# A change to a kernel

A Trainium2 kernel in raw Bass for eight cores. Each change is traced through the code before it is run; then its result is given, and at the end why.

## The inputs

From the reference program:

~~~python
kernel_name = 'mk_prb_d1_jaxref_1024_345941'
def setup_inputs(seed: int = 0):
    np.random.seed(seed)
    _w = jnp.asarray
    def _L0_attn_setup():
        import jax, jax.numpy as jnp
        import numpy as np
        from jax import lax
        D_MODEL = 1024
        N_HEADS = 8
        D_HEAD = 64
        D_INNER = N_HEADS * D_HEAD
        B, T = (4, 4096)
        LN_EPS = 1e-05
        NORM_EPS = 1e-12
        key = jax.random.key(seed)
        ks = jax.random.split(key, 6)
        s_proj = (2.0 / (D_MODEL + D_INNER)) ** 0.5
        x = jax.random.normal(ks[0], (B, T, D_MODEL), jnp.float32)
        Wq = jax.random.normal(ks[1], (D_MODEL, D_INNER), jnp.float32) * s_proj
        Wk = jax.random.normal(ks[2], (D_MODEL, D_INNER), jnp.float32) * s_proj
        Wv = jax.random.normal(ks[3], (D_MODEL, D_INNER), jnp.float32) * s_proj
        Wa = jax.random.normal(ks[4], (D_MODEL, D_INNER), jnp.float32) * s_proj
        ba = jnp.full((D_INNER,), 3.0, jnp.float32)
        Wo = jax.random.normal(ks[5], (D_INNER, D_MODEL), jnp.float32) * s_proj
        gamma = jnp.ones((D_MODEL,), jnp.float32)
        beta = jnp.zeros((D_MODEL,), jnp.float32)
        return {'x': x, 'Wq': Wq, 'Wk': Wk, 'Wv': Wv, 'Wa': Wa, 'ba': ba, 'Wo': Wo, 'gamma': gamma, 'beta': beta}
    _L0_attn_in = _L0_attn_setup()
    def _L0_ffn_setup():
        import jax, jax.numpy as jnp
        import numpy as np
        D_IN, D_HID = (1024, 4096)
        def _ternary(key, shape):
            return jax.random.randint(key, shape, -1, 2).astype(jnp.float32)
        def _tlin(x, w, s):
            return jnp.einsum('bsi,oi->bso', x, w) * s
        key = jax.random.key(seed)
        ks = jax.random.split(key, 12)
        inv = lambda fan: 1.0 / np.sqrt(fan).astype(np.float32)
        return {'x': jax.random.normal(ks[0], (4, 2048, D_IN), dtype=jnp.float32), 'w1_w': _ternary(ks[1], (D_HID, D_IN)), 'w1_s': jax.random.uniform(ks[2], (D_HID,), dtype=jnp.float32) * inv(D_IN), 'w2_w': _ternary(ks[3], (D_HID, D_IN)), 'w2_s': jax.random.uniform(ks[4], (D_HID,), dtype=jnp.float32) * inv(D_IN), 'h1_w': _ternary(ks[5], (D_HID, D_HID)), 'h1_s': jax.random.uniform(ks[6], (D_HID,), dtype=jnp.float32) * inv(D_HID), 'h2_w': _ternary(ks[7], (D_HID, D_HID)), 'h2_s': jax.random.uniform(ks[8], (D_HID,), dtype=jnp.float32) * inv(D_HID), 'w3_w': _ternary(ks[9], (D_IN, D_HID)), 'w3_s': jax.random.uniform(ks[10], (D_IN,), dtype=jnp.float32) * inv(D_HID)}
    _L0_ffn_in = _L0_ffn_setup()
    _d = {
        "L0_attn_x": _L0_attn_in["x"],
        "L0_attn_Wq": _L0_attn_in["Wq"],
        "L0_attn_Wk": _L0_attn_in["Wk"],
        "L0_attn_Wv": _L0_attn_in["Wv"],
        "L0_attn_Wa": _L0_attn_in["Wa"],
        "L0_attn_ba": _L0_attn_in["ba"],
        "L0_attn_Wo": _L0_attn_in["Wo"],
        "L0_attn_gamma": _L0_attn_in["gamma"],
        "L0_attn_beta": _L0_attn_in["beta"],
        "L0_ffn_w1_w": _L0_ffn_in["w1_w"],
        "L0_ffn_w1_s": _L0_ffn_in["w1_s"],
        "L0_ffn_w2_w": _L0_ffn_in["w2_w"],
        "L0_ffn_w2_s": _L0_ffn_in["w2_s"],
        "L0_ffn_h1_w": _L0_ffn_in["h1_w"],
        "L0_ffn_h1_s": _L0_ffn_in["h1_s"],
        "L0_ffn_h2_w": _L0_ffn_in["h2_w"],
        "L0_ffn_h2_s": _L0_ffn_in["h2_s"],
        "L0_ffn_w3_w": _L0_ffn_in["w3_w"],
        "L0_ffn_w3_s": _L0_ffn_in["w3_s"],
    }
    _x0 = _d["L0_attn_x"]
    _d["L0_attn_x"] = jax.random.normal(jax.random.fold_in(jax.random.key(seed), 1), (8, 2048, 1024), dtype=_x0.dtype)
    del _x0
    return _d
~~~

## The kernel

This version passes the check below. Parts that the changes do not touch are left out, as marked.

~~~python
import numpy as np
from contextlib import ExitStack
import concourse.bass as bass
import concourse.mybir as mybir
from concourse.bass_utils import run_bass_kernel_spmd
F32 = mybir.dt.float32
BF16 = mybir.dt.bfloat16
AF = mybir.ActivationFunctionType
ALU = mybir.AluOpType
NCORES = 8
D = 1024
DI = 512
DH = 4096
T = 2048
TH = T // 2
NT128 = TH // 128
NTT = TH // 512
NDC = D // 128
NIC = DI // 128
NHC = DH // 128
CHUNK = 128
NCH = TH // CHUNK
LN_EPS = 1e-5
CLAMP = 87.0
N_U = NHC * NTT
N_W = NDC * NTT
NKC = NHC // 2
LAYER_PAIRS = (NHC // 2, NHC // 2, NDC // 2)
LAYER_OFF = (0, NHC // 2, NHC)
N_P = NHC + NDC // 2
N_STEP = 7
AFTER_P1, AFTER_P2, AFTER_P6, AFTER_P5, AFTER_P7, AFTER_P3, AFTER_P4 = range(1, 8)
NSLOT = 8
RA11, RS1, RA21, RA12, RA22 = range(5)
RING_FREE = (AFTER_P6, AFTER_P5, AFTER_P7, AFTER_P3, AFTER_P4)
def ring_index(g, j):
    return 5 * g + 3 * (g // N_P + 1) + j
def slot(g, j):
    return ring_index(g, j) % NSLOT
def u_slot(h, j):
    return ((5 * N_P + 3) * h + j) % NSLOT
SLOT_LOADS = {}
# ... lines 43 to 46 left out
        SLOT_LOADS[_g, _j] = _n[slot(_g, _j)]
AT_INDEX = {ring_index(_g, _j): (_g, _j) for _g in range(2 * N_P) for _j in range(5)}
LAYER_IN = (dict(B11=0, B12=1, B21=2, B22=3, T1=4, T2=5, T3=1, T4=6),
            dict(B11=7, B12=8, B21=9, B22=10, T1=0, T2=2, T3=8, T4=5),
            dict(B11=4, B12=1, B21=3, B22=6, T1=7, T2=9, T3=1, T4=2))
LAYER_OUT = ((7, 8, 9, 10), (4, 1, 3, 6))
PIECES = ((0, 4), (4, 8), (8, 12), (12, 15), (15, 16))
NPC = len(PIECES)
U_ORDER = [i // 2 + NKC * (i % 2) for i in range(NHC)]
A_AT = (2, 4, 22, 24)
K_AT = (6, 8, 26, 28)
Q_AT = (10, 12, 30, 32)
V_AT = 14
SQ_AFTER, TK_AFTER, QK_AFTER = 3, 8, 3
SC_AT = 38
WO_AT = 47
T_AT = (44, 48, 52, 60)
S_AT = 58
SLOTS = N_U
G_INDEX = {}
for _k in range(SLOTS):
    for _p in range(NIC):
        for _name, _at in (("a", A_AT), ("k", K_AT), ("q", Q_AT)):
            if _k in (_at[_p], _at[_p] + 1):
                G_INDEX[_name, _p, _k - _at[_p]] = len(G_INDEX)
# ... lines 72 to 79 left out
N_G = len(G_INDEX)
PROJ = [("a", 0), ("a", 1), ("k", 0), ("k", 1), ("q", 0), ("q", 1),
        ("a", 2), ("a", 3), ("k", 2), ("k", 3), ("q", 2), ("q", 3)]
LN_STATS, LN_SCALE, LN_TURN, LN_BACK, LN_EVERY = 3, 4, 5, 6, 3
CONSTS = (("ban", NIC), ("gam", NDC), ("bet", NDC), ("s1c", NHC), ("s2c", NHC), ("hs1c", NHC),
          ("hs2c", NHC), ("s3c", NDC))
N_CONST = sum(_w for _, _w in CONSTS)
def build_program():
    nc = bass.Bass("TRN2", target_bir_lowering=False, dynamic_dma_scratch_size=8192)
    def din(name, shape):
        return nc.dram_tensor(name, shape, F32, kind="ExternalInput").ap()
# ... lines 91 to 103 left out
    out_d = nc.dram_tensor("out", [D, T], F32, kind="ExternalOutput").ap()
    res_d = nc.dram_tensor("res", [D, T], F32, kind="Internal").ap()
    with ExitStack() as ctx:
        def sem(name):
            return ctx.enter_context(nc.semaphore(name))
        def sems(name, n):
            return [sem(f"{name}{i}") for i in range(n)]
        def ps(name, shape, dt, c):
            return c.enter_context(nc.psum_tensor(name, shape, dt))
# ... lines 113 to 117 left out
        x_ld = sems("x_ld", 8)
# ... lines 119 to 124 left out
        ve_xe = sem("ve_xe")
# ... lines 126 to 130 left out
        pe_gate = sem("pe_gate")
        pe_u = sem("pe_u")
        ac_u = sem("ac_u")
        ve_u = sem("ve_u")
# ... lines 135 to 170 left out
        ve_out = sem("ve_out")
        out_st = sems("out_st", 8)
        top = nc.sbuf_base + (-nc.sbuf_base) % 32
        def sb(name, shape, dt):
            nonlocal top
            size = 4 if dt == F32 else 2
            for n in shape[1:]:
                size *= n
            t = nc.alloc_sbuf_tensor_at(name, shape, dt, offset=top)
            top += size + (-size) % 32
            return t
# ... lines 182 to 191 left out
        ban, gam, bet, s1c, s2c, hs1c, hs2c, s3c = (col[name] for name, _ in CONSTS)
# ... lines 193 to 199 left out
        save = [sb(f"save{i}", [128, 512], F32) for i in range(2)]
# ... lines 201 to 214 left out
        xn = sb("xn", [128, NDC * TH], BF16)
# ... lines 216 to 238 left out
        wv_at = top
        wv = sb("wv", [128, NIC * NDC * 128], BF16)
        top = wv_at
        wo = sb("wo", [128, NIC * D], BF16)
        top = region_at[10]
        xf_t = [sb(f"xf_t{i}", [128, 512], F32) for i in range(8)]
        top = region_at[0]
        res_t = [sb(f"res_t{i}", [128, 512], F32) for i in range(8)]
        with ExitStack() as c:
            pT_xn = [ps(f"pT_xn{i}", [128, 1024], BF16, c) for i in range(3)]
            pT_x2 = [ps(f"pT_x2{i}", [128, 1024], BF16, c) for i in range(3)]
        with ExitStack() as c:
            pu, pG, pH = [], [], []
            for i in range(2):
                pu.append(ps(f"pu{2 * i}", [128, 512], F32, c))
                pG.append(ps(f"pG{i}", [128, 512], F32, c))
                pu.append(ps(f"pu{2 * i + 1}", [128, 512], F32, c))
                pH.append(ps(f"pH{i}", [128, 512], F32, c))
        with ExitStack() as c:
            pTk = [None, None]
# ... lines 259 to 274 left out
        def cols(t, c, ti):
            return t[:, c * TH + ti * 512: c * TH + (ti + 1) * 512]
        def operand(st, name, c0, c1):
            return region[LAYER_IN[st][name]][:, c0 * 512:c1 * 512]
        def u_out(oc, ti):
            name = ("B11", "B12", "B21", "B22")[2 * (oc // NKC) + ti]
            return operand(0, name, oc % NKC, oc % NKC + 1)
        def tile_cols(t, tt):
            return t[:, :].rearrange("q (c t) -> q c t", t=TH)[:, :, tt * 128:(tt + 1) * 128]
        def wait_xn_evicted(e, g):
            if g >= NT128:
                e.wait_ge(ac_xe, g - NT128 // 2 + 1)
            elif g % 2 == 0:
                e.wait_ge(ve_xe, g // 2 + 1)
            else:
                e.wait_ge(ac_xe, g // 2 + 1)
        def wait_xn2_evicted(e, g):
            if g >= NT128:
                e.wait_ge(ac_x2, g - NT128 // 2 + 1)
            elif g % 2 == 0:
                e.wait_ge(ac_x2, g // 2 + 1)
            else:
                e.wait_ge(ve_x2, g // 2 + 1)
        def x_tile(g):
            return x_tm[g][:, :] if g < NT128 else x_tm[NT128 + g % 2][:, :]
        def ln_bank(g):
            return g % 3 if g < NT128 else 3
        def ln_tile_at(h, st, n, step):
            tt, r = divmod(n - step, LN_EVERY)
            return tt if h == 0 and st == 2 and r == 0 and 0 <= tt < NT128 else None
        def proj_loads(h, j):
            return 16 * (len(PROJ) // 2 * h + j // 2 + 1)
        def u_loads(h, i):
            return 16 * (len(range(i % 3, NHC, 3)) * h + i // 3 + 1)
        def sync_program(sp):
            def load_x(h, tt):
                g = NT128 * h + tt
                sp.dma_start(out=x_tile(g), in_=x_d[g * 128:(g + 1) * 128, :]).then_inc(x_ld[tt], 16)
            for tt in range(NT128):
                load_x(0, tt)
                if tt == 1:
                    sp.dma_start(out=cv[:, :], in_=cv_d[:, :]).then_inc(vec_ld, 16)
            for h in range(2):
                t0h = h * TH
                def rows(dram, dc, ti):
                    return dram[dc * 128:(dc + 1) * 128, t0h + ti * 512:t0h + (ti + 1) * 512]
                def load_xf(j):
                    if j == 0:
                        sp.wait_ge(ac_ci, NIC * (h + 1))
                    elif j == 4:
                        sp.wait_ge(pe_o, NCH * (h + 1))
                    elif j >= 8:
                        sp.wait_ge(res_st[j % 8], 16 * (2 * h + j // 8))
                    sp.dma_start(out=xf_t[j % 8][:, :], in_=rows(xf_d, j // NTT, j % NTT)
                                 ).then_inc(xf_ld[j % 8], 16)
                for j in range(8):
                    load_xf(j)
                for j in range(N_W):
                    sp.wait_ge(ve_wo, N_W * h + j + 1)
                    sp.dma_start(out=rows(res_d, j // NTT, j % NTT), in_=xf_t[j % 8][:, :]
                                 ).then_inc(res_st[j % 8], 16)
# ... lines 336 to 339 left out
                def load_res(c):
                    for q in range(4):
                        i = 4 * c + q
                        if i >= 8:
                            sp.wait_ge(out_st[i % 8], 16 * (2 * h + i // 8))
                        sp.dma_start(out=res_t[i % 8][:, :],
                                     in_=rows(res_d, c + LAYER_PAIRS[2] * (q // 2), q % 2)
                                     ).then_inc(rt_ld[i % 8], 16)
                def next_x(tt):
                    if h == 0:
                        if tt >= 2:
                            sp.wait_ge(ve_sc, NT128 + tt - 1)
                        load_x(1, tt)
# ... lines 353 to 358 left out
                for c in range(LAYER_PAIRS[2]):
                    sp.wait_ge(ve_out, N_W * h + 4 * (c + 1))
                    for q in range(4):
                        i = 4 * c + q
                        sp.dma_start(out=rows(out_d, c + LAYER_PAIRS[2] * (q // 2), q % 2),
                                     in_=res_t[i % 8][:, :]).then_inc(out_st[i % 8], 16)
                    if c == 0:
                        next_x(3)
# ... lines 367 to 374 left out
            for i in range(8):
                sp.wait_ge(out_st[i], 16 * 4)
        def gpsimd_program(gp):
            n = 0
            def done(op):
                nonlocal n
                op.then_inc(gp_const, 1)
                n += 1
                gp.wait_ge(gp_const, n)
            def load_u(h, i):
                k = N_U * h + 2 * i
                if i >= 3:
                    gp.wait_ge(pe_u, k - 4)
                gp.dma_start(out=w1b[3 * h + i % 3][:, :], in_=w1_d[U_ORDER[i]].rearrange("p c o -> p (c o)")
                             ).then_inc(u1_ld[i % 3], 16)
                gp.dma_start(out=w2b[3 * h + i % 3][:, :], in_=w2_d[U_ORDER[i]].rearrange("p c o -> p (c o)")
                             ).then_inc(u2_ld[i % 3], 16)
            def load_proj(h, j):
                name, p = PROJ[j]
                if j >= 2:
                    gp.wait_ge(pe_pj, N_G * h + G_INDEX[PROJ[j - 2] + (1,)] + 1)
                gp.dma_start(out=wp[j % 2][:, :], in_=proj_w[name][p].rearrange("q c o -> q (c o)")
                             ).then_inc(wp_ld[j % 2], 16)
            def load_weights(h, st, c, j):
                g = N_P * h + LAYER_OFF[st] + c
                before = ring_index(g, j) - NSLOT
                if before in AT_INDEX:
                    pg, pj = AT_INDEX[before]
                    gp.wait_ge(pe_w, N_STEP * pg + RING_FREE[pj])
                    if pj == RA11:
                        gp.wait_ge(ve_s4, pg + 1)
                elif before >= 0:
                    gp.wait_ge(pe_u, N_U * (h + 1))
                oc = c + (LAYER_PAIRS[st] if j in (RA21, RA22) else 0)
                k0 = NKC if j in (RA12, RA22) else 0
# ... lines 410 to 418 left out
            done(gp.memset(e2[:, :], 0.0))
            for p in range(NIC):
                done(gp.memset(S_bf[p][:, :], 0.0))
            done(gp.affine_select(out=ident_b[:, :], in_=ident_b[:, :], compare_op=ALU.not_equal,
                                  fill=1.0, base=0, pattern=[[-1, 128]], channel_multiplier=1))
            done(gp.affine_select(out=mask2[:, :], in_=mask2[:, :], compare_op=ALU.is_ge,
                                  fill=0.0, base=0, pattern=[[1, 128]], channel_multiplier=-1))
            done(gp.memset(e2[0:64, 0:64], 1.0))
            done(gp.memset(e2[64:128, 64:128], 1.0))
            load_u(0, 1)
            load_u(0, 2)
            for h in range(2):
                if h:
                    gp.wait_ge(pe_w, N_STEP * (N_P * h - 1))
                    load_u(h, 0)
                    load_u(h, 1)
                    load_u(h, 2)
                    gp.wait_ge(pe_w, N_STEP * (N_P * h - 1) + AFTER_P6)
                load_proj(h, 0)
                load_proj(h, 1)
                gp.dma_start(out=wv[:, :], in_=wv_d.rearrange("q c o -> q (c o)")).then_inc(wv_ld, 16)
                for i in range(3, NHC):
                    load_u(h, i)
                    for j in range(2, len(PROJ)):
                        name, p = PROJ[j - 2]
                        if 2 * i - 4 == {"a": A_AT, "k": K_AT, "q": Q_AT}[name][p] + 2:
                            load_proj(h, j)
                    if 2 * i - 4 == V_AT + NT128:
                        gp.wait_ge(pe_pj, N_G * h + G_INDEX["v", NT128 - 1] + 1)
                        gp.dma_start(out=wo[:, :], in_=wo_d.rearrange("q c o -> q (c o)")).then_inc(wo_ld, 16)
                    if i >= NHC - 8 and i % 2 == 0:
                        load_weights(h, 0, 0, (RA11, RA21, RA22, RA12)[(i - NHC + 8) // 2])
                for st in range(3):
                    for c in range(LAYER_PAIRS[st]):
                        for j in (RA11, RA21, RA12, RA22):
                            if st or c:
                                load_weights(h, st, c, j)
        def tensor_program(pe):
            def turn_tile(g):
                b = ln_bank(g)
                pe.wait_ge(ve_ln, g + 1)
                for src, dst, done in ((xn_tile[g % 2], pT_xn[b], pe_tx), (ln2_tile[g % 2], pT_x2[b], pe_t2)):
                    for dc in range(NDC):
                        op = pe.transpose(dst[:, dc * 128:(dc + 1) * 128],
                                          src[:, dc * 128:(dc + 1) * 128], ident_b[:, :])
                    op.then_inc(done, 1)
            def ln():
                for tt in range(NT128):
                    if tt >= 3:
                        wait_xn_evicted(pe, tt - 3)
                        wait_xn2_evicted(pe, tt - 3)
                    turn_tile(tt)
            def turn(h, st, n):
                tt = ln_tile_at(h, st, n, LN_TURN)
                if tt is not None:
                    if tt:
                        wait_xn_evicted(pe, NT128 + tt - 1)
                        wait_xn2_evicted(pe, NT128 + tt - 1)
                    turn_tile(NT128 + tt)
            def gate_and_value(h, k):
                i, ti, K = k // NTT, k % NTT, N_U * h + k
                if k >= 2:
                    pe.wait_ge(ve_u, K - 1)
                for wb, ld, bank, done in ((w1b[3 * h + i % 3], u1_ld[i % 3], pu[2 * (k % 2)], pe_gate),
                                           (w2b[3 * h + i % 3], u2_ld[i % 3], pu[2 * (k % 2) + 1], pe_u)):
                    pe.wait_ge(ld, u_loads(h, i))
                    for ic in range(NDC):
                        op = pe.matmul(bank[:, :], wb[:, ic * 128:(ic + 1) * 128], cols(xn, ic, ti),
                                       start=(ic == 0), stop=(ic == NDC - 1))
                    op.then_inc(done, 1)
            def bank_g(h, idx):
                n = N_G * h + idx
                if idx < 2:
                    if h:
                        pe.wait_ge(ve_out, N_W * h)
                else:
                    pe.wait_ge(ac_pj, n - 1)
                return n % 2
            def slots(h):
                for k in range(SLOTS):
                    gate_and_value(h, k)
                    for j, (name, p) in enumerate(PROJ):
                        at = {"a": A_AT, "k": K_AT, "q": Q_AT}[name][p]
                        if k in (at, at + 1):
                            ti = k - at
                            pe.wait_ge(wp_ld[j % 2], proj_loads(h, j))
                            bank = pG[bank_g(h, G_INDEX[name, p, ti])]
                            for ic in range(NDC):
                                op = pe.matmul(bank[:, :], wp[j % 2][:, ic * 128:(ic + 1) * 128],
# ... lines 508 to 592 left out
            def product(st, g, bank, block, of, start):
                w, b = ring[slot(g, block)], LAYER_IN[st][of]
                for kc in range(NKC):
                    op = pe.matmul(bank[:, :], w[:, kc * 128:(kc + 1) * 128],
                                   region[b][:, kc * 512:(kc + 1) * 512],
                                   start=(start and kc == 0), stop=True, skip_group_check=True)
                op.then_inc(pe_w, 1)
            def loaded(g, block):
                pe.wait_ge(w_ld[slot(g, block)], 16 * SLOT_LOADS[g, block])
            def layers(h):
                for st in range(3):
                    for c in range(LAYER_PAIRS[st]):
                        g = N_P * h + LAYER_OFF[st] + c
                        X, Y, Z = pX[g % 2], pY[g % 2], pZ[g % 2]
                        before = 3 * h + st
                        if c >= 2 and st < 2:
                            pe.wait_ge(ac_g, 4 * (NHC * h + LAYER_OFF[st] + c - 1))
                        elif c >= 2:
                            pe.wait_ge(ve_out, N_W * h + 4 * (c - 1))
                        elif st:
                            pe.wait_ge(ac_g, 4 * (NHC * h + LAYER_OFF[st] + c - 1))
                        elif c == 0:
                            pe.wait_ge(ve_u, N_U * (h + 1) - 1)
                        else:
                            pe.wait_ge(ve_wo, N_W * (h + 1))
                        loaded(g, RA11)
                        product(st, g, X, RA11, "B11", True)
                        turn(h, st, 7 * c)
                        loaded(g, RA12)
                        if st and c == 0:
                            pe.wait_ge(ac_g, 4 * (NHC * h + LAYER_OFF[st]))
                        product(st, g, Y, RA12, "B21", True)
                        turn(h, st, 7 * c + 1)
                        pe.wait_ge(ac_sv, 3 * g + 1)
                        pe.wait_ge(ve_s2, g + 1)
                        pe.wait_ge(ve_t["T2"], NPC * (before + 1))
                        product(st, g, X, RA11, "T2", False)
                        turn(h, st, 7 * c + 2)
                        pe.wait_ge(ve_s1, g + 1)
                        pe.wait_ge(ve_t["T1"], NPC * (before + 1))
                        product(st, g, Z, RS1, "T1", True)
                        turn(h, st, 7 * c + 3)
                        pe.wait_ge(ac_sv, 3 * g + 2)
                        pe.wait_ge(ve_s3, g + 1)
                        pe.wait_ge(ve_t["T3"], NPC * (before + 1))
                        product(st, g, X, RA21, "T3", False)
                        turn(h, st, 7 * c + 4)
                        pe.wait_ge(ac_sv, 3 * g + 3)
                        pe.wait_ge(ve_s4, g + 1)
                        product(st, g, Z, RA12, "B22", False)
                        turn(h, st, 7 * c + 5)
                        pe.wait_ge(ve_c, 3 * g + 2)
                        pe.wait_ge(ve_t["T4"], NPC * (before + 1))
                        loaded(g, RA22)
                        product(st, g, X, RA22, "T4", False)
                        turn(h, st, 7 * c + 6)
            pe.wait_ge(gp_const, 14)
            ln()
            for h in range(2):
                for g in range(NT128 * (h + 1) - 2, NT128 * (h + 1)):
                    wait_xn_evicted(pe, g)
                    wait_xn2_evicted(pe, g)
                if h:
                    pe.wait_ge(ve_out, N_W * h - 4)
                slots(h)
                layers(h)
        def vector_program(ve):
            ch = 0
            def chain(op):
                nonlocal ch
                op.then_inc(ve_ch, 1)
                ch += 1
            def ln_stats(g):
                xt, st_, mv = x_tile(g), stats[g % 3], mvcol[g % 3]
                ve.wait_ge(x_ld[g % NT128], 16 * (g // NT128 + 1))
                if g >= 3:
                    ve.wait_ge(ve_ln, g - 2)
                ve.bn_stats(st_[:, 0:6], xt[:, 0:512])
                chain(ve.bn_stats(st_[:, 6:12], xt[:, 512:1024]))
                ve.wait_ge(ve_ch, ch)
                ve.bn_aggr(mv[:, 0:2], st_[:, 0:12]).then_inc(ve_st, 1)
            def ln_scale(g):
                mv = mvcol[g % 3]
                ve.wait_ge(ac_rs, g + 1)
                if g >= 2:
                    ve.wait_ge(pe_t2, g - 1)
                ve.tensor_scalar(xn_tile[g % 2][:, :], x_tile(g), mv[:, 0:1], mv[:, 3:4],
                                 ALU.subtract, ALU.mult).then_inc(ve_sc, 1)
                ve.wait_ge(ve_sc, g + 1)
                ve.tensor_scalar(ln2_tile[g % 2][:, :], xn_tile[g % 2][:, :], mv[:, 7:8], None,
                                 ALU.mult).then_inc(ve_ln, 1)
            def ln():
                def back(tt):
                    if tt % 2 == 0:
                        ve.wait_ge(pe_tx, tt + 1)
                        ve.tensor_copy(tile_cols(xn, tt), pT_xn[tt % 3][:, :]).then_inc(ve_xe, 1)
                    else:
                        ve.wait_ge(pe_t2, tt + 1)
                        for dc in range(NDC):
                            op = ve.tensor_scalar(xn2[:, dc * TH + tt * 128: dc * TH + (tt + 1) * 128],
                                                  pT_x2[tt % 3][:, dc * 128:(dc + 1) * 128],
                                                  gam[:, dc:dc + 1], bet[:, dc:dc + 1], ALU.mult, ALU.add)
                        op.then_inc(ve_x2, 1)
                ln_stats(0)
                ln_stats(1)
                ve.wait_ge(vec_ld, 16)
                for tt in range(NT128):
                    ln_scale(tt)
                    if tt + 2 < NT128:
                        ln_stats(tt + 2)
                    if tt:
                        back(tt - 1)
                back(NT128 - 1)
            def ln_ahead(h, st, n):
                tt = ln_tile_at(h, st, n, LN_STATS)
                if tt is not None:
                    ln_stats(NT128 + tt)
                tt = ln_tile_at(h, st, n, LN_SCALE)
                if tt is not None:
                    ln_scale(NT128 + tt)
            def slots(h):
                for k in range(SLOTS):
                    for p in range(NIC):
# ... lines 716 to 726 left out
                        if k == K_AT[p] + SQ_AFTER:
                            ve.wait_ge(ac_pj, N_G * h + G_INDEX["k", p, 1] + 1)
                            ve.tensor_tensor(k2[par][:, :], k_sb[par][:, :], k_sb[par][:, :],
                                             ALU.mult).then_inc(ve_k2, 1)
                        if k == K_AT[p] + SQ_AFTER + 3:
                            ve.wait_ge(ac_pj, N_G * h + G_INDEX["sq", p, 1] + 1)
                            ve.tensor_tensor(k_sb[par][:, :], k_sb[par][:, :], rn[par][:, :],
                                             ALU.mult).then_inc(ve_kn, 1)
                            ve.wait_ge(ve_kn, e + 1)
                            ve.wait_ge(ac_ci, e + 1)
                            ve.tensor_tensor(k_sb[par][:, :], k_sb[par][:, :], cinv[par][:, :],
                                             ALU.mult).then_inc(ve_kd, 1)
                        if k == K_AT[p] + SQ_AFTER + 4:
                            ve.wait_ge(ve_kd, e + 1)
                            ve.tensor_tensor(kr[par][:, :].rearrange("q (n c) -> q n c", c=CHUNK),
                                             k_sb[par][:, :].rearrange("q (n c) -> q n c", c=CHUNK),
                                             cend[p][:, :].unsqueeze(2).broadcast_to([128, NCH, CHUNK]),
                                             ALU.mult).then_inc(ve_kr, 1)
                        if k == Q_AT[p] + QK_AFTER:
                            ve.wait_ge(ac_pj, N_G * h + G_INDEX["q", p, 1] + 1)
                            ve.tensor_tensor(q_sb[p][:, :], q_sb[p][:, :], ktm[p][:, :],
                                             ALU.mult).then_inc(ve_qd, 1)
                        half = k - Q_AT[p] - QK_AFTER - 1
                        if half in (0, 1):
# ... lines 751 to 768 left out
                    for j in range(2 * (k - WO_AT - 1), 2 * (k - WO_AT - 1) + 2):
                        if 0 <= j < N_W:
                            xt = xf_t[j % 8][:, :]
                            ve.wait_ge(pe_wo, N_W * h + j + 1)
                            ve.wait_ge(ve_xf, N_W * h + j + 1)
                            ve.scalar_tensor_tensor(xt, (pG[0], pG[1], pH[0], pH[1])[j % 4][:, :], 0.0, xt,
                                                    ALU.bypass, ALU.add).then_inc(ve_wo, 1)
                    for j in range(2 * (k - WO_AT), 2 * (k - WO_AT) + 2):
                        if 0 <= j < N_W:
                            xt = xf_t[j % 8][:, :]
                            ve.wait_ge(xf_ld[j % 8], 16 * (2 * h + j // 8 + 1))
                            ve.tensor_tensor(xt, xt, cols(xn, j // NTT, j % NTT), ALU.add).then_inc(ve_xf, 1)
                    for q in range(NPC - 1):
                        for n, name in enumerate(("T1", "T2", "T3", "T4")):
                            if k == T_AT[q] + n:
                                if q == 0 and n == 0:
                                    ve.wait_ge(ac_pj, N_G * (h + 1))
                                if q == 0 and name == "T4":
                                    ve.wait_ge(pe_o, NCH * (h + 1))
                                ve.wait_ge(ve_u, N_U * h + 4 * PIECES[q][1])
                                act_sum(h, 0, name, q)
                    if k == S_AT:
                        sums_ahead(N_P * h)
                    oc, ti, K = U_ORDER[k // NTT], k % NTT, N_U * h + k
                    if h and oc < NKC and oc % 2 == 0 and ti == 0:
                        ve.wait_ge(out_st[oc // 2], 16 * 2 * h)
                    ve.wait_ge(ac_u, K + 1)
                    ve.wait_ge(pe_u, K + 1)
                    ve.scalar_tensor_tensor(u_out(oc, ti), pu[2 * (k % 2) + 1][:, :], s2c[:, oc:oc + 1],
                                            save[k % 2][:, :], ALU.mult, ALU.mult).then_inc(ve_u, 1)
                ve.wait_ge(ve_u, N_U * (h + 1))
                for name in ("T1", "T2", "T3", "T4"):
                    act_sum(h, 0, name, NPC - 1)
            def act_sum(h, st, name, q):
                c0, c1 = PIECES[q]
                n = NPC * (3 * h + st) + q + 1
                if name == "T1":
                    op = ve.tensor_tensor(operand(st, "T1", c0, c1), operand(st, "B12", c0, c1),
                                          operand(st, "B11", c0, c1), ALU.subtract)
                elif name == "T2":
                    ve.wait_ge(ve_t["T1"], n)
                    op = ve.tensor_tensor(operand(st, "T2", c0, c1), operand(st, "B22", c0, c1),
                                          operand(st, "T1", c0, c1), ALU.subtract)
                elif name == "T3":
                    ve.wait_ge(ve_t["T1"], n)
                    op = ve.tensor_tensor(operand(st, "T3", c0, c1), operand(st, "B22", c0, c1),
                                          operand(st, "B12", c0, c1), ALU.subtract)
                else:
                    ve.wait_ge(ve_t["T2"], n)
                    op = ve.tensor_tensor(operand(st, "T4", c0, c1), operand(st, "B21", c0, c1),
                                          operand(st, "T2", c0, c1), ALU.subtract)
                op.then_inc(ve_t[name], 1)
            def loaded(g, block):
                ve.wait_ge(w_ld[slot(g, block)], 16 * SLOT_LOADS[g, block])
            def sums_ahead(g):
                before = ring_index(g, RS1) - NSLOT
                if before in AT_INDEX:
                    pg, pj = AT_INDEX[before]
                    ve.wait_ge(pe_w, N_STEP * pg + RING_FREE[pj])
                elif before >= 0:
                    ve.wait_ge(pe_u, N_U * (g // N_P + 1))
                a11, s1, a21, a22 = (ring[slot(g, j)][:, :] for j in (RA11, RS1, RA21, RA22))
                loaded(g, RA21)
                loaded(g, RA22)
                ve.tensor_tensor(s1, a21, a22, ALU.add).then_inc(ve_s1, 1)
                loaded(g, RA11)
                ve.tensor_tensor(a21, a11, a21, ALU.subtract).then_inc(ve_s3, 1)
            def layers(h):
                for st in range(3):
                    for c in range(LAYER_PAIRS[st]):
                        g = N_P * h + LAYER_OFF[st] + c
                        X, Y, Z = pX[g % 2], pY[g % 2], pZ[g % 2]
# ... lines 841 to 843 left out
                        def to_output(bank, q):
                            i = 4 * c + q
                            t = res_t[i % 8][:, :]
                            ve.wait_ge(rt_ld[i % 8], 16 * (2 * h + i // 8 + 1))
                            ve.scalar_tensor_tensor(t, bank, s3c[:, oc[q // 2]:oc[q // 2] + 1], t,
                                                    ALU.mult, ALU.add).then_inc(ve_out, 1)
# ... lines 850 to 901 left out
                        if last:
                            ve.wait_ge(ac_g, 4 * (NHC * h + LAYER_OFF[st] + c) + 4)
                            for name in ("T1", "T2", "T3", "T4"):
                                act_sum(h, st + 1, name, NPC - 1)
            ve.wait_ge(gp_const, 14)
            ln()
            ve.tensor_scalar(ban[:, :], ban[:, :], -1.0, None, ALU.mult).then_inc(ve_ban, 1)
            for h in range(2):
                slots(h)
                layers(h)
        def scalar_program(ac):
            ch = 0
            def chain(op):
                nonlocal ch
                op.then_inc(ac_ch, 1)
                ch += 1
                ac.wait_ge(ac_ch, ch)
            def ln_front(g):
                mv = mvcol[g % 3]
                ac.wait_ge(ve_st, g + 1)
                chain(ac.activation(mv[:, 2:3], mv[:, 1:2], AF.Ln, bias=cc[:, 0:1]))
                chain(ac.activation(mv[:, 3:4], mv[:, 2:3], AF.Exp, scale=-0.5))
                chain(ac.activation(mv[:, 4:5], mv[:, 2:3], AF.Exp, scale=-1.0))
                chain(ac.activation(mv[:, 6:7], mv[:, 1:2], AF.Ln, bias=cc[:, 0:1],
                                    scale=mv[:, 4:5]))
                ac.activation(mv[:, 7:8], mv[:, 6:7], AF.Exp, scale=-0.5).then_inc(ac_rs, 1)
            def xn_back(g):
                ac.wait_ge(pe_tx, g + 1)
                ac.copy(tile_cols(xn, g % NT128), pT_xn[ln_bank(g)][:, :]).then_inc(ac_xe, 1)
            def xn2_back(g):
                ac.wait_ge(pe_t2, g + 1)
                for dc in range(NDC):
                    t0 = dc * TH + g % NT128 * 128
                    op = ac.activation(xn2[:, t0:t0 + 128], pT_x2[ln_bank(g)][:, dc * 128:(dc + 1) * 128],
                                       AF.Identity, bias=bet[:, dc:dc + 1], scale=gam[:, dc:dc + 1])
                op.then_inc(ac_x2, 1)
            def ln():
                def back(tt):
                    if tt % 2:
                        xn_back(tt)
                    else:
                        xn2_back(tt)
                ln_front(0)
                ln_front(1)
                ac.wait_ge(vec_ld, 16)
                for tt in range(NT128):
                    if tt + 2 < NT128:
                        ln_front(tt + 2)
                    if tt:
                        back(tt - 1)
                back(NT128 - 1)
            def ln_ahead(h, st, n):
                tt = ln_tile_at(h, st, n, LN_STATS)
                if tt is not None:
                    ln_front(NT128 + tt)
                tt = ln_tile_at(h, st, n, LN_BACK)
                if tt is not None:
                    xn_back(NT128 + tt)
                    xn2_back(NT128 + tt)
            def slots(h):
                def piece(*name):
                    idx = G_INDEX[name]
                    ac.wait_ge(pe_pj, N_G * h + idx + 1)
                    return pG[idx % 2][:, :]
                for k in range(SLOTS):
                    for p in range(NIC):
                        e, par = NIC * h + p, p % 2
                        ti = k - A_AT[p] - 1
                        if ti in (0, 1):
                            ac.activation(tsc[par][:, ti * 512:(ti + 1) * 512], piece("a", p, ti), AF.Exp,
                                          bias=ban[:, p:p + 1], scale=-1.0).then_inc(ac_pj, 1)
                        ti = k - K_AT[p] - 1
                        if ti in (0, 1):
# ... lines 975 to 984 left out
                    for p in range(NIC):
                        ti = k - K_AT[p] - SQ_AFTER - 1
                        if ti in (0, 1):
                            bank = piece("sq", p, ti)
                            chain(ac.activation(bank, bank, AF.Ln, bias=cc[:, 1:2]))
                            ac.activation(rn[p % 2][:, ti * 512:(ti + 1) * 512], bank, AF.Exp,
                                          scale=-0.5).then_inc(ac_pj, 1)
                    for p in range(NIC):
                        if k == K_AT[p] + TK_AFTER + 1:
# ... lines 994 to 996 left out
                    for p in range(NIC):
# ... lines 998 to 1001 left out
                        if k == A_AT[p] + 4:
                            ac.wait_ge(ve_scan, e + 1)
                            ac.activation(ktm[p][:, :], tsc[par][:, :], AF.Exp, scale=-1.0)
                            ends = tsc[par][:, :].rearrange("q (n c) -> q n c", c=CHUNK)[:, :, CHUNK - 1]
                            ac.activation(cend[p][:, :], ends, AF.Exp, scale=-1.0).then_inc(ac_ce, 1)
                        if k == A_AT[p] + 6:
                            ac.wait_ge(ve_cl, e + 1)
                            if p >= 2:
                                ac.wait_ge(pe_pj, N_G * h + G_INDEX["tk", p - 2] + 1)
                            ac.activation(cinv[par][:, :], tsc[par][:, :], AF.Exp).then_inc(ac_ci, 1)
                    n = k - SC_AT - 1
                    if 0 <= n < NCH:
                        ac.wait_ge(pe_o, NCH * h + n + 1)
                        ac.copy(o_sb[:, :].rearrange("q (p t) -> q p t", t=TH)[:, :, n * CHUNK:(n + 1) * CHUNK],
                                pH[n % 2][:, :].rearrange("q (p c) -> q p c", c=CHUNK)).then_inc(ac_o, 1)
                    oc, K = U_ORDER[k // NTT], N_U * h + k
                    if k >= 2:
                        ac.wait_ge(ve_u, K - 1)
                    elif h and k == 0:
                        ac.wait_ge(ve_out, N_W * h)
                    ac.wait_ge(pe_gate, K + 1)
                    ac.activation(save[k % 2][:, :], pu[2 * (k % 2)][:, :], AF.Silu,
                                  scale=s1c[:, oc:oc + 1]).then_inc(ac_u, 1)
            def layers(h):
                for st in range(3):
                    for c in range(LAYER_PAIRS[st]):
                        g = N_P * h + LAYER_OFF[st] + c
                        X, Y, Z = pX[g % 2], pY[g % 2], pZ[g % 2]
                        def gelu(src, q):
                            oc = c + (NKC if q >= 2 else 0)
                            ac.activation(region[LAYER_OUT[st][q]][:, c * 512:(c + 1) * 512], src, AF.Gelu,
                                          scale=layer_scale[st][:, oc:oc + 1]).then_inc(ac_g, 1)
                        ac.wait_ge(pe_w, N_STEP * g + AFTER_P1)
                        if st == 2 and c:
                            ac.wait_ge(ve_out, N_W * h + 4 * c)
                        elif st or c:
                            ac.wait_ge(ac_g, 4 * (NHC * h + LAYER_OFF[st] + c) - 2)
                        ac.copy(save[0][:, :], X[:, :]).then_inc(ac_sv, 1)
                        ln_ahead(h, st, 7 * c)
                        if st < 2:
                            if st == 0 and c == 0:
                                for j in range(8):
                                    ac.wait_ge(res_st[j], 16 * 2 * (h + 1))
                            ac.wait_ge(ve_c, 3 * g + 1)
                            gelu(Y[:, :], 0)
                        ln_ahead(h, st, 7 * c + 1)
                        ac.wait_ge(pe_w, N_STEP * g + AFTER_P6)
                        if st == 0 and c == 0:
                            ac.wait_ge(ve_u, N_U * (h + 1))
                        else:
                            ac.wait_ge(ve_c, 3 * g)
                        ac.copy(save[1][:, :], X[:, :]).then_inc(ac_sv, 1)
                        ln_ahead(h, st, 7 * c + 2)
                        ac.wait_ge(pe_w, N_STEP * g + AFTER_P5)
                        ac.wait_ge(ve_c, 3 * g + 1)
                        ac.copy(save[0][:, :], Z[:, :]).then_inc(ac_sv, 1)
                        for n in range(7 * c + 3, 7 * c + 7):
                            ln_ahead(h, st, n)
                        if st < 2:
                            ac.wait_ge(ve_c, 3 * g + 2)
                            gelu(save[0][:, :], 3)
                            ac.wait_ge(ve_c, 3 * g + 3)
                            gelu(Z[:, :], 1)
                            ac.wait_ge(pe_w, N_STEP * g + AFTER_P4)
                            gelu(X[:, :], 2)
# ... lines 1067 to 1081 left out
    def blocks(a, k, n):
        return np.ascontiguousarray(np.asarray(a).reshape(k, 128, n, 128).transpose(2, 1, 0, 3))
# ... lines 1084 to 1111 left out
~~~

## The check

Each version is built for the chip and then run in the instruction-level simulator with its race detector on. The run must end, and the outputs must be finite and agree with the reference within bounds. A version can fail by a data race, a semaphore race, a deadlock, NaN or inf, wrong values, a read of memory that it has not written, or a refusal by the build. The simulator fills memory that was never written with NaN and refuses most reads of bytes that still belong to an earlier tile.

## Change 1, to the kernel above

~~~diff
--- before.py
+++ after.py
@@ -53,13 +53,17 @@
 PIECES = ((0, 4), (4, 8), (8, 12), (12, 15), (15, 16))
 NPC = len(PIECES)
 U_ORDER = [i // 2 + NKC * (i % 2) for i in range(NHC)]
-A_AT = (2, 4, 22, 24)
-K_AT = (6, 8, 26, 28)
-Q_AT = (10, 12, 30, 32)
-V_AT = 14
+U_UNIT = [(i, ti) for ti in range(NTT) for i in range(3)]
+U_UNIT += [(i, ti) for i in range(3, NHC) for ti in range(NTT)]
+U_DONE = [max(k for k, u in enumerate(U_UNIT) if u[0] == i) + 1 for i in range(NHC)]
+EARLY = 3
+A_AT = (3, 5, 23, 25)
+K_AT = (7, 9, 27, 29)
+Q_AT = (11, 13, 31, 33)
+V_AT = 15
 SQ_AFTER, TK_AFTER, QK_AFTER = 3, 8, 3
-SC_AT = 38
-WO_AT = 47
+SC_AT = 39
+WO_AT = 48
 T_AT = (44, 48, 52, 60)
 S_AT = 58
 SLOTS = N_U
@@ -245,8 +249,12 @@
         top = region_at[0]
         res_t = [sb(f"res_t{i}", [128, 512], F32) for i in range(8)]
         with ExitStack() as c:
-            pT_xn = [ps(f"pT_xn{i}", [128, 1024], BF16, c) for i in range(3)]
-            pT_x2 = [ps(f"pT_x2{i}", [128, 1024], BF16, c) for i in range(3)]
+            pT_xn, pT_x2 = [], []
+            for i in range(2):
+                ps(f"gapd{i}", [128, 512], F32, c)
+                pT_xn.append(ps(f"pT_xn{i}", [128, 1024], BF16, c))
+                ps(f"gape{i}", [128, 512], F32, c)
+                pT_x2.append(ps(f"pT_x2{i}", [128, 1024], BF16, c))
         with ExitStack() as c:
             pu, pG, pH = [], [], []
             for i in range(2):
@@ -298,7 +306,7 @@
         def x_tile(g):
             return x_tm[g][:, :] if g < NT128 else x_tm[NT128 + g % 2][:, :]
         def ln_bank(g):
-            return g % 3 if g < NT128 else 3
+            return g % 2 if g < NT128 else 2
         def ln_tile_at(h, st, n, step):
             tt, r = divmod(n - step, LN_EVERY)
             return tt if h == 0 and st == 2 and r == 0 and 0 <= tt < NT128 else None
@@ -382,9 +390,8 @@
                 n += 1
                 gp.wait_ge(gp_const, n)
             def load_u(h, i):
-                k = N_U * h + 2 * i
                 if i >= 3:
-                    gp.wait_ge(pe_u, k - 4)
+                    gp.wait_ge(pe_u, N_U * h + U_DONE[i - 3])
                 gp.dma_start(out=w1b[3 * h + i % 3][:, :], in_=w1_d[U_ORDER[i]].rearrange("p c o -> p (c o)")
                              ).then_inc(u1_ld[i % 3], 16)
                 gp.dma_start(out=w2b[3 * h + i % 3][:, :], in_=w2_d[U_ORDER[i]].rearrange("p c o -> p (c o)")
@@ -425,8 +432,11 @@
                                   fill=0.0, base=0, pattern=[[1, 128]], channel_multiplier=-1))
             done(gp.memset(e2[0:64, 0:64], 1.0))
             done(gp.memset(e2[64:128, 64:128], 1.0))
+            gp.wait_ge(x_ld[4], 16)
             load_u(0, 1)
+            gp.wait_ge(x_ld[5], 16)
             load_u(0, 2)
+            gp.wait_ge(x_ld[7], 16)
             for h in range(2):
                 if h:
                     gp.wait_ge(pe_w, N_STEP * (N_P * h - 1))
@@ -441,9 +451,9 @@
                     load_u(h, i)
                     for j in range(2, len(PROJ)):
                         name, p = PROJ[j - 2]
-                        if 2 * i - 4 == {"a": A_AT, "k": K_AT, "q": Q_AT}[name][p] + 2:
+                        if 2 * i - 4 <= {"a": A_AT, "k": K_AT, "q": Q_AT}[name][p] + 2 < 2 * i - 2:
                             load_proj(h, j)
-                    if 2 * i - 4 == V_AT + NT128:
+                    if 2 * i - 4 <= V_AT + NT128 < 2 * i - 2:
                         gp.wait_ge(pe_pj, N_G * h + G_INDEX["v", NT128 - 1] + 1)
                         gp.dma_start(out=wo[:, :], in_=wo_d.rearrange("q c o -> q (c o)")).then_inc(wo_ld, 16)
                     if i >= NHC - 8 and i % 2 == 0:
@@ -463,11 +473,22 @@
                                           src[:, dc * 128:(dc + 1) * 128], ident_b[:, :])
                     op.then_inc(done, 1)
             def ln():
-                for tt in range(NT128):
-                    if tt >= 3:
-                        wait_xn_evicted(pe, tt - 3)
-                        wait_xn2_evicted(pe, tt - 3)
+                def turn(tt):
+                    if tt >= 2:
+                        wait_xn_evicted(pe, tt - 2)
+                        wait_xn2_evicted(pe, tt - 2)
                     turn_tile(tt)
+                for tt in range(4):
+                    turn(tt)
+                wait_xn_evicted(pe, 2)
+                wait_xn_evicted(pe, 3)
+                gate_and_value(0, 0)
+                turn(4)
+                gate_and_value(0, 1)
+                turn(5)
+                turn(6)
+                gate_and_value(0, 2)
+                turn(7)
             def turn(h, st, n):
                 tt = ln_tile_at(h, st, n, LN_TURN)
                 if tt is not None:
@@ -476,7 +497,7 @@
                         wait_xn2_evicted(pe, NT128 + tt - 1)
                     turn_tile(NT128 + tt)
             def gate_and_value(h, k):
-                i, ti, K = k // NTT, k % NTT, N_U * h + k
+                (i, ti), K = U_UNIT[k], N_U * h + k
                 if k >= 2:
                     pe.wait_ge(ve_u, K - 1)
                 for wb, ld, bank, done in ((w1b[3 * h + i % 3], u1_ld[i % 3], pu[2 * (k % 2)], pe_gate),
@@ -491,11 +512,15 @@
                 if idx < 2:
                     if h:
                         pe.wait_ge(ve_out, N_W * h)
+                    else:
+                        for g in (NT128 - 2, NT128 - 1):
+                            wait_xn_evicted(pe, g)
+                            wait_xn2_evicted(pe, g)
                 else:
                     pe.wait_ge(ac_pj, n - 1)
                 return n % 2
             def slots(h):
-                for k in range(SLOTS):
+                for k in range(0 if h else EARLY, SLOTS):
                     gate_and_value(h, k)
                     for j, (name, p) in enumerate(PROJ):
                         at = {"a": A_AT, "k": K_AT, "q": Q_AT}[name][p]
@@ -651,8 +676,8 @@
             for h in range(2):
                 for g in range(NT128 * (h + 1) - 2, NT128 * (h + 1)):
                     wait_xn_evicted(pe, g)
-                    wait_xn2_evicted(pe, g)
                 if h:
+                    wait_xn2_evicted(pe, NT128 * (h + 1) - 1)
                     pe.wait_ge(ve_out, N_W * h - 4)
                 slots(h)
                 layers(h)
@@ -681,16 +706,24 @@
                 ve.wait_ge(ve_sc, g + 1)
                 ve.tensor_scalar(ln2_tile[g % 2][:, :], xn_tile[g % 2][:, :], mv[:, 7:8], None,
                                  ALU.mult).then_inc(ve_ln, 1)
+            def gated(h, k):
+                oc, ti, K = U_ORDER[U_UNIT[k][0]], U_UNIT[k][1], N_U * h + k
+                if h and oc < NKC and oc % 2 == 0 and ti == 0:
+                    ve.wait_ge(out_st[oc // 2], 16 * 2 * h)
+                ve.wait_ge(ac_u, K + 1)
+                ve.wait_ge(pe_u, K + 1)
+                ve.scalar_tensor_tensor(u_out(oc, ti), pu[2 * (k % 2) + 1][:, :], s2c[:, oc:oc + 1],
+                                        save[k % 2][:, :], ALU.mult, ALU.mult).then_inc(ve_u, 1)
             def ln():
                 def back(tt):
                     if tt % 2 == 0:
                         ve.wait_ge(pe_tx, tt + 1)
-                        ve.tensor_copy(tile_cols(xn, tt), pT_xn[tt % 3][:, :]).then_inc(ve_xe, 1)
+                        ve.tensor_copy(tile_cols(xn, tt), pT_xn[tt % 2][:, :]).then_inc(ve_xe, 1)
                     else:
                         ve.wait_ge(pe_t2, tt + 1)
                         for dc in range(NDC):
                             op = ve.tensor_scalar(xn2[:, dc * TH + tt * 128: dc * TH + (tt + 1) * 128],
-                                                  pT_x2[tt % 3][:, dc * 128:(dc + 1) * 128],
+                                                  pT_x2[tt % 2][:, dc * 128:(dc + 1) * 128],
                                                   gam[:, dc:dc + 1], bet[:, dc:dc + 1], ALU.mult, ALU.add)
                         op.then_inc(ve_x2, 1)
                 ln_stats(0)
@@ -702,6 +735,8 @@
                         ln_stats(tt + 2)
                     if tt:
                         back(tt - 1)
+                    if tt >= NT128 - EARLY:
+                        gated(0, tt - NT128 + EARLY)
                 back(NT128 - 1)
             def ln_ahead(h, st, n):
                 tt = ln_tile_at(h, st, n, LN_STATS)
@@ -789,13 +824,8 @@
                                 act_sum(h, 0, name, q)
                     if k == S_AT:
                         sums_ahead(N_P * h)
-                    oc, ti, K = U_ORDER[k // NTT], k % NTT, N_U * h + k
-                    if h and oc < NKC and oc % 2 == 0 and ti == 0:
-                        ve.wait_ge(out_st[oc // 2], 16 * 2 * h)
-                    ve.wait_ge(ac_u, K + 1)
-                    ve.wait_ge(pe_u, K + 1)
-                    ve.scalar_tensor_tensor(u_out(oc, ti), pu[2 * (k % 2) + 1][:, :], s2c[:, oc:oc + 1],
-                                            save[k % 2][:, :], ALU.mult, ALU.mult).then_inc(ve_u, 1)
+                    if h or k >= EARLY:
+                        gated(h, k)
                 ve.wait_ge(ve_u, N_U * (h + 1))
                 for name in ("T1", "T2", "T3", "T4"):
                     act_sum(h, 0, name, NPC - 1)
@@ -935,6 +965,15 @@
                     op = ac.activation(xn2[:, t0:t0 + 128], pT_x2[ln_bank(g)][:, dc * 128:(dc + 1) * 128],
                                        AF.Identity, bias=bet[:, dc:dc + 1], scale=gam[:, dc:dc + 1])
                 op.then_inc(ac_x2, 1)
+            def silu(h, k):
+                oc, K = U_ORDER[U_UNIT[k][0]], N_U * h + k
+                if k >= 2:
+                    ac.wait_ge(ve_u, K - 1)
+                elif h and k == 0:
+                    ac.wait_ge(ve_out, N_W * h)
+                ac.wait_ge(pe_gate, K + 1)
+                ac.activation(save[k % 2][:, :], pu[2 * (k % 2)][:, :], AF.Silu,
+                              scale=s1c[:, oc:oc + 1]).then_inc(ac_u, 1)
             def ln():
                 def back(tt):
                     if tt % 2:
@@ -949,6 +988,8 @@
                         ln_front(tt + 2)
                     if tt:
                         back(tt - 1)
+                    if tt >= NT128 - EARLY:
+                        silu(0, tt - NT128 + EARLY)
                 back(NT128 - 1)
             def ln_ahead(h, st, n):
                 tt = ln_tile_at(h, st, n, LN_STATS)
@@ -1014,14 +1055,8 @@
                         ac.wait_ge(pe_o, NCH * h + n + 1)
                         ac.copy(o_sb[:, :].rearrange("q (p t) -> q p t", t=TH)[:, :, n * CHUNK:(n + 1) * CHUNK],
                                 pH[n % 2][:, :].rearrange("q (p c) -> q p c", c=CHUNK)).then_inc(ac_o, 1)
-                    oc, K = U_ORDER[k // NTT], N_U * h + k
-                    if k >= 2:
-                        ac.wait_ge(ve_u, K - 1)
-                    elif h and k == 0:
-                        ac.wait_ge(ve_out, N_W * h)
-                    ac.wait_ge(pe_gate, K + 1)
-                    ac.activation(save[k % 2][:, :], pu[2 * (k % 2)][:, :], AF.Silu,
-                                  scale=s1c[:, oc:oc + 1]).then_inc(ac_u, 1)
+                    if h or k >= EARLY:
+                        silu(h, k)
             def layers(h):
                 for st in range(3):
                     for c in range(LAYER_PAIRS[st]):
~~~

### Trace

1. The hunks in order.
 - Constants: adds `U_UNIT`, `U_DONE` and `EARLY = 3`. `A_AT`, `K_AT`, `Q_AT`, `V_AT`, `SC_AT` and `WO_AT` each rise by 1; `T_AT` and `S_AT` stay.
 - PSUM: two `pT_xn` and two `pT_x2` banks with gaps between them; `ln_bank` becomes `g % 2`, else 2.
 - GpSimd: `load_u` waits on `U_DONE`; new `x_ld` waits; slot tests for `load_proj` and `wo` become ranges.
 - TensorE: `ln` interleaves units 0-2; `bank_g` takes over xn2 waits; `slots` starts at 3 in half 0.
 - VectorE and ScalarE: `gated` and `silu` are factored out and called in `ln` at tt 5, 6 and 7.

2. PSUM layout. Each `[128, 1024]` BF16 or `[128, 512]` F32 tensor is 2 KiB, one bank. The order is gapd0, pT_xn0, gape0, pT_x20, gapd1, pT_xn1, gape1, pT_x21, on banks 0 to 7. The next block places pu0, pG0, pu1, pH0, pu2, pG1, pu3, pH1 on the same banks. So `pu` holds 0, 2, 4, 6 and the transposes hold 1, 3, 5, 7. Early matmuls share no bank with transposes.

3. Is index 2 valid for `g >= 8`? The old list had three entries and index 3 was used, so an entry is added in the left-out lines after `pTk`. With two entries the same addition lands at index 2. Those lines are unseen, but the printed use fits.

4. Unit order. `U_UNIT` is (0,0),(1,0),(2,0),(0,1),(1,1),(2,1),(3,0),(3,1)... `U_DONE` is 4, 5, 6, 8, 10... Loading i=3 into i=0's buffer waits `pe_u` 4, that is k=0..3, and k=3 is the last use of i=0. i=4 waits 5, i=5 waits 6, and i=6 waits 8. `u_loads` counts loads in i order, which has not changed. Early units use i=0,1,2 with counts of 16. The buffers hold.

5. Transposes on TensorE. `turn(2)` waits for tile 0's evictions, `turn(3)` for tile 1's; then `wait_xn_evicted(pe, 2)` and 3. Unit 0 reads `cols(xn, ic, 0)`, which is tiles 0-3, all evicted. Tiles 4-7 go to other columns. For k=3 (ti=1), tiles 4 and 5 were awaited by `turn(6)` and `turn(7)`, 6 and 7 by the main loop.

6. Can the three engines lock?
 - VectorE at tt=5: `ln_scale(5)` needs `pe_t2` 4 (turns 0-3). `back(4)` needs turn 4, which follows unit 0 on TensorE; unit 0 needs xn tiles 2 (VectorE, tt=3) and 3 (ScalarE, tt=4). `gated(0,0)` needs `ac_u` 1; ScalarE reaches `silu(0,0)` after `ln_front(7)`, whose `ve_st` 8 comes from `ln_stats(7)`, issued earlier in the same VectorE trip.
 - tt=6: `ln_scale(6)` needs `pe_t2` 5. `back(5)` needs turn 5, after unit 1, which has no `ve_u` wait; turn 5 needs `ve_ln` 6, already given. `gated(0,1)` needs `silu(0,1)`, which waits only on `pe_gate` 2.
 - tt=7: `ln_scale(7)` needs `pe_t2` 6. `back(6)` needs turn 6, which needs `ve_ln` 7 from tt=6. Unit 2 waits `ve_u` 1, already given. Turn 7 needs `ve_ln` 8, issued before `gated(0,2)`.
 No cycle.

7. Bank and buffer reuse. Unit 2 rewrites pu0 and pu1 after `ve_u` 1, and `gated(0,0)` itself waited on `ac_u` 1, so ScalarE's read of pu0 is over too. `silu(0,2)` rewrites `save[0]` after `ve_u` 1. Transpose banks: turn tt waits both evictions of tt-2, and VectorE reads `tt % 2`, matching `ln_bank`.

8. Removed xn2 waits. For half 0 they move into `bank_g` at idx 0 and 1; idx 0 is ("a",0,0) at slot 3, the first printed projection. `bank_g` is evaluated before its matmuls, and waits `ac_x2` 4 and `ve_x2` 4, covering all eight tiles. pG0 and pG1 overlay pT_xn0 and pT_xn1, whose tiles 6 and 7 were awaited. For half 1, g=15 demands `ac_x2` 12, which includes g=14's 11.

9. GpSimd. The `x_ld` waits rest on half-0 loads that have no wait of their own. The constant increments come earlier, so `gp_const` 14 is not held up. Range test: at+2 = 5, 7, 9, 11, 13, 15, 25, 27, 29, 31 gives i = 4, 5, 6, 7, 8, 9, 14, 15, 16, 17, one load each. At i=4, `load_proj` waits for ("a",0,1) in slot 4; of GpSimd that slot needs only loaded weights. `wo`: V_AT+8 = 23 gives i=13, waiting on v7. If v7 is in slot 22, units 22 and 23 use i=11, loaded earlier. No stall.

10. Early output writes. Unit 0 writes the first 1 KiB of region 0, unit 1 the first of region 2 (oc=16), unit 2 the second of region 0. Might x tiles or layer-norm scratch lie there? The placements are left out. If the eight 4 KiB x tiles run contiguously from a region boundary, those bytes belong to tile 0 or 4. Both are read only by VectorE, before tt=5. This stays an open residue, not a shown fault.

11. `T_AT` unmoved. T1 at k=44 waits `ac_pj` N_G; the late pieces are q at 35 and tk near 38. T4 at 47 waits `pe_o`; ScalarE waits for the same eighth count at 39+7+1 = 47. TensorE slot 47 needs `ve_u` only through unit 45, so VectorE stopping at 47 does not block it. The last `pe_wo` wait on VectorE moves from k=55 to 56, past T4's third piece at 55. Would that uncover `o_sb` or `wo`? `wv`, which shares `wo`'s bytes, is reloaded once P6 of the last pair is done, when B22=6 is still to be read, so `wo` is not in region 6. `o_sb`'s place is left out. ScalarE's wait on all `res_st` before writing regions 7-10 suggests it sits there.

12. Pieces under the new order: the first 16 units are i=0..7, both ti, which are chunks 0-3 of all four blocks, so `4*PIECES[q][1]` still holds. In half 1, oc=0 waits `out_st[0]` before oc=1 writes the rest of that 2 KiB. `silu(1,0)` still waits all `ve_out`.

13. Weighing: no fault follows from the printed lines. The riskiest new access is unit 0's read of xn while later tiles are being turned, closed by `wait_xn_evicted(pe, 2)` and 3 with the disjoint banks. What remains is aliasing in left-out placements. The forecast is a pass.

Verdict before the run: it passes the check (chance of passing: 82 in 100).

### Result

The version passed the check. It also gave the right result on a Trainium2 chip.

## Why change 1 passed

A near version deadlocked:

~~~text
DeadlockException: Deadlock detected!
simulate(): machine quiescent with 5 timeline(s) still parked — deadlock:
  Core 0: PL waits for PE, PE waits for PL.
  Core 0: PL is stuck at I-466 (EventSemaphore, just before kernel.py:395): pe_u (Sem130) is 8 and must be >= 10. PE I-1661 (Matmult, kernel.py:507) would add 1, but comes 28 instructions after I-1633, where PE is stuck; 119 more instructions would add to it.
  Core 0: PE is stuck at I-1633 (EventSemaphore, just before kernel.py:532): wp_ld0 (Sem133) is 16 and must be >= 32. PL I-868 (DMACopy, kernel.py:403) would add 16, but comes 402 instructions after I-466, where PL is stuck.
[cut]
~~~

From that version to this one:

~~~diff
--- before.py
+++ after.py
@@ -452,7 +452,7 @@
                     for j in range(2, len(PROJ)):
                         name, p = PROJ[j - 2]
-                        if 2 * i - 4 == {"a": A_AT, "k": K_AT, "q": Q_AT}[name][p] + 2:
+                        if 2 * i - 4 <= {"a": A_AT, "k": K_AT, "q": Q_AT}[name][p] + 2 < 2 * i - 2:
                             load_proj(h, j)
-                    if 2 * i - 4 == V_AT + NT128:
+                    if 2 * i - 4 <= V_AT + NT128 < 2 * i - 2:
                         gp.wait_ge(pe_pj, N_G * h + G_INDEX["v", NT128 - 1] + 1)
                         gp.dma_start(out=wo[:, :], in_=wo_d.rearrange("q c o -> q (c o)")).then_inc(wo_ld, 16)
~~~

The place most easily broken was the feeding of projection weights. With `A_AT = (3, 5, 23, 25)` and the other tables moved to odd slots, `at + 2` is odd, while `2 * i - 4` is always even. The near version's `==` is therefore never true: no `load_proj(h, j)` with j of 2 or more is issued, nor the `wo` load, since `V_AT + NT128` is 23.

The message shows the first consequence. `pe_u` at 8 means units 0 to 7 are done, so PE is in slot 7, where `("k", 0)` (j = 2) needs `wp_ld0` at 32. It holds 16, from `load_proj(0, 0)`. PL has gone on to `load_u(0, 7)`, which waits for `U_DONE[4]`, 10. The DMA that would add 16, I-868, is likely half 1's `load_proj(1, 0)`.

Here `2 * i - 4 <= ... + 2 < 2 * i - 2` covers the two slots 2i-4 and 2i-3, so each value matches exactly one i. For j = 2 the value is 5 and i is 4: the load follows `load_u(0, 4)`, waits for the product in slot 4, and so depends on nothing that comes after slot 7's own wait for it. The previous passing kernel's even tables let `==` match. The rule comes from the code; the message confirms the cycle.

The trace in hindsight. The forecast was right. Step 9 decided it: it ran the range test for all ten reloads (i = 4 to 9 and 14 to 17, one each) and for `wo` (i = 13), and those counts hold, though it did not say that equality would match none. Steps 3, 10 and 11 rested partly on left-out lines: the third transpose bank, the x-tile placement, and where `o_sb` and `wo` lie. The pass settles these for the simulator, and the chip run gave the right result.

To carry over. When slot constants shift by one, recompute every equality test that pairs them with a stepped index: here an even `2 * i - 4` could never equal an odd `at + 2`, and the weight loads silently vanished.
